# A change to a kernel

A Trainium2 kernel in raw Bass. Each change is traced through the code before it is run; then its result is given, and at the end why.

## The kernel

This version passes the check below. Parts that the changes do not touch are left out, as marked.

~~~python
from contextlib import ExitStack
import concourse.bass as bass
from concourse import mybir
P = 128
G = 4
R = 16
NRBF = 20
HIGH, MID, LOW = range(3)
STACK = [(HIGH, HIGH), (HIGH, MID), (HIGH, LOW), (MID, HIGH), (MID, MID), (LOW, HIGH)]
ONES = len(STACK) * NRBF
KF = ONES + 3
WORDS = (KF + 1) // 2
# ... lines 13 to 24 left out
I32 = mybir.dt.int32
def ceil_to(n, m):
    return (n + m - 1) // m * m
def gnn_kernel(nc, x, src, dst, edge_attr, edge_type, edge_weight, w_in, w_f1, b_f1, w_f2, b_f2,
               w_o1, b_o1, w_o2, b_o2, w_rel, w_root, bias_rel, out):
    N = x.shape[0]
    E = src.shape[0]
    LAYERS = w_rel.shape[0]
    NB = -(-N // P)
    NBP = ceil_to(NB, G)
    TE = ceil_to(-(-E // P), 2 * G)
    T = ceil_to((E + (P - 1) * NB) // P, 4 * G)
    NG = TE // G
    FULL = E // (G * P)
    REST = E - FULL * G * P
    CHUNKS = next(d for d in range(-(-NG // P), NG + 1) if NG % d == 0)
    CR = NG // CHUNKS
# ... lines 42 to 47 stand in the diff
    def dram(name, shape, dt=F32):
        return nc.dram_tensor(name, shape, dt).ap()
    recs = dram("edges_by_dst_block", [E + P, REC])
# ... lines 51 to 58 stand in the diff
    def halves(e, count, group, peel_last=False):
        for h in range(2):
            group(0, h)
        with e.Fori(1, count - peel_last) as i:
            for h in range(2):
                group(i, h)
        if peel_last:
            for h in range(2):
                group(count - 1, h)
    def staggered(e, count, first, second):
# ... lines 69 to 75 stand in the diff
            second(i, 0)
        second(count - 1, 1)
    def pipeline(e, count, step):
# ... lines 79 to 85 stand in the diff
        step((i - 1, 1), (i, 0), (i, 1))
        step((i, 0), (i, 1), None)
        step((i, 1), None, None)
    taken = {}
    def unique(name):
        taken[name] = taken.get(name, 0) + 1
        return name if taken[name] == 1 else f"{name}_{taken[name]}"
    ctx = ExitStack()
    with ctx:
        def sb(name, shape, dt=F32, c=ctx):
# ... lines 96 to 103 stand in the diff
        onesf = sb("onesf", [P, P])
        onesb = sb("onesb", [P, P], BF16)
        before = sb("before", [P, P], BF16)
        notbefore = sb("notbefore", [P, P], BF16)
        maps = sb("maps", [P, T], I32)
        blk_d = sb("blk_d", [P, T])
        blk_s = sb("blk_s", [P, T])
        unsorted = sb("unsorted", [P, 1], I32)
        starts = sb("starts", [P, 2, NB])
        loc = sb("loc", [P, T])
        row = sb("row", [P, T])
        typ = sb("typ", [P, T])
# ... lines 116 to 122 stand in the diff
            _, values = nc.values_load_multi_w_load_instructions(
                maps[lane:lane + 1, bass.ds(first, count)], engines=[e.engine], min_val=0, max_val=most,
                skip_runtime_bounds_check_because="the tile maps are clamped to this range")
            return values
# ... lines 127 to 135 left out
        with ExitStack() as c:
# ... lines 137 to 157 left out
            s_pad, s_in, s_pool, s_v = sem("pads_set", c), sem("keys_loaded", c), sem("pool_consts", c), sem("dve_step", c)
            s_cnt, s_num, s_tend, s_tcol = sem("counted", c), sem("numbers", c), sem("tile_ends", c), sem("tile_ends_col", c)
# ... lines 160 to 167 left out
            with nc.Block() as block:
# ... lines 169 to 202 left out
                def _(e):
                    steps = [0]
                    def then_wait(ins):
                        steps[0] += 1
                        ins.then_inc(s_v, 1)
                        e.wait_ge(s_v, steps[0])
# ... lines 209 to 277 left out
                    for n in range(2):
                        blk = (blk_d, blk_s)[n]
                        for q in range(0, T, CH):
# ... lines 281 to 285 left out
                            then_wait(e.scalar_tensor_tensor(out=offs[:, :], in0=iotat[:, q:q + CH], scalar=float(P),
                                                             in1=ps_o[:, :], op0=ALU.mult, op1=ALU.add))
                            lane = 64 * n + 32
                            e.tensor_scalar(maps[lane:lane + 32, q:q + CH], offs[lane:lane + 32, :],
                                            float(E), None, ALU.min).then_inc(s_mapd, 1)
                            e.wait_ge(s_mapd, done)
                @block.tensor
                def _(e):
# ... lines 294 to 298 left out
                    for f in range(6):
                        for ch in range(CHUNKS):
# ... lines 301 to 303 left out
                            for k in range(G):
                                mm = e.transpose(ps_t[:, done % 2, k * CR:(k + 1) * CR], lanes[:, k, :],
                                                 identf[0:CR, 0:CR])
                            mm.then_inc(s_tr, 1)
                    e.wait_ge(s_cnt, 2 * NB)
                    for n in range(2):
                        e.matmul(ps_row[:, n, :], onesf[:, :], cnt[:, n, :], start=True, stop=True)
                        mm = e.matmul(ps_col[0:NB, n:n + 1], cnt[:, n, :], onesf[:, 0:1], start=True, stop=True)
                    mm.then_inc(s_num, 1)
                    e.wait_ge(s_tend, 1)
                    for n in range(2):
                        mm = e.matmul(ps_col[0:NB, 2 + n:3 + n], tend[0:1, n, :], onesf[0:1, 0:1], start=True, stop=True)
                    mm.then_inc(s_tcol, 1)
                    e.wait_ge(s_past, 1)
                    done = 0
                    for n in range(2):
                        for q in range(0, T, CH):
                            wait(e, s_mapd, done)
                            e.matmul(ps_b[:, :], onesb[0:NB, :], past[0:NB, n, q:q + CH], start=True, stop=True)
# ... lines 323 to 328 stand in the diff
        def rank_before(e, ranks, hot, at):
            e.matmul(ranks[:, :, :], before[:, :], hot[:, at:at + RG, :], start=False, stop=True,
# ... lines 331 to 338 left out
        with sorting, ExitStack() as c:
# ... lines 340 to 357 left out
            def split_act(e, g, h, tiles, first, stored, was):
                n = tiles
                e.wait_ge(*first)
# ... lines 361 to 366 left out
                ins.then_inc(s_hi, 1)
                settle(e)
                e.activation(rec[h][:, 0:n, WORDS:REC], aux[:, bass.ds(g * n, n), :], ACT.Copy).then_inc(s_rec, 1)
# ... lines 370 to 478 left out
                def _(e):
                    def by_group(i, h):
                        split_act(e, 2 * i + h, h, G, (s_f[h], 16 * (i + 1)), s_sc[h], i * (16 * G))
                    def wide(i, h):
                        last = WIDE > 1 and isinstance(i, int) and 2 * i + h == NG // WIDE - 1
                        split_act(e, 2 * i + h, h, WIDE * G, (s_f[h], 16 * (i + 1 + last)), s_out[h], 16 * i)
                    e.wait_ge(s_tail, 4)
                    out_of_order = e.value_load(unsorted[0:1, 0:1], min_val=0, max_val=P)
                    with e.If(out_of_order > 0):
                        halves(e, HALF_E, by_group)
                    with e.Else():
                        halves(e, HALF_E // WIDE, wide, peel_last=True)
# ... lines 491 to 521 left out
            hT = sb("hT", [P, G, P], c=c)
            left = sb("left", [P, G, P], c=c)
# ... lines 524 to 526 left out
            s_v, s_var, s_std = sem("dve_step", c), sem("variances_ready", c), sem("std_ready", c)
            s_hn, s_tr, s_hT, s_hf = sem("h_ready", c), sem("h_turned", c), sem("hT_ready", c), sem("hf_ready", c)
# ... lines 529 to 532 left out
                def _(e):
                    e.dma_start(win[:, :], w_in).then_inc(s_in, 16)
                    e.wait_ge(s_set, 1)
                    e.dma_start(xs[:, 0:NB - 1, :], x[0:(NB - 1) * P, :].rearrange("(m p) f -> p m f", p=P)).then_inc(s_in, 16)
                    e.dma_start(xs[0:LAST, NB - 1, :], x[(NB - 1) * P:N, :]).then_inc(s_in, 16)
                    e.wait_ge(s_in, 48)
                    e.dma_start(xpad.rearrange("(m p) f -> p m f", p=P), xs[:, :, :]).then_inc(s_out, 16)
                    e.wait_ge(s_out, 16)
# ... lines 541 to 555 left out
                    def then_wait(ins):
                        steps[0] += 1
                        ins.then_inc(s_v, 1)
                        e.wait_ge(s_v, steps[0])
# ... lines 560 to 580 left out
                def _(e):
                    e.wait_ge(s_var, 1)
                    e.activation(std[:, :], var[:, :], ACT.Sqrt).then_inc(s_std, 1)
                    for n in range(NBP // G):
                        e.wait_ge(s_tr, n + 1)
                        wait(e, s_hf, n)
                        e.activation(hT[:, :, :], ps_tr[:, :, :], ACT.Relu).then_inc(s_hT, 1)
                @block.tensor
                def _(e):
                    e.wait_ge(s_in, 48)
                    for n in range(NBP // G):
                        e.wait_ge(s_hn, n + 1)
                        wait(e, s_hT, n)
                        for k in range(G):
                            mm = e.transpose(ps_tr[:, k, :], hn[:, k, :], identf[:, :])
                        mm.then_inc(s_tr, 1)
                        e.wait_ge(s_hT, n + 1)
                        wait(e, s_sub, n)
                        for k in range(G):
                            mm = e.matmul(ps_hf[:, k, :], hT[:, k, :], win[:, :], start=True, stop=True)
                        mm.then_inc(s_hf, 1)
        with messages, ExitStack() as c:
# ... lines 603 to 649 left out
            with nc.Block() as block:
# ... lines 651 to 661 left out
                    def group(i, h):
                        g = 2 * i + h
                        wait(e, s_fp, g - 1)
                        wait(e, s_late, g - 1)
                        wait(e, s_key, g - 1)
                        wait(e, s_typ, g - 1)
                        first = tile_values(e, 32, g * G, E)
                        for k in range(G):
                            e.dma_start(rec[h][:, k, :], recs[bass.ds(first[k], P), :]).then_inc(s_rec[h], 16)
# ... lines 671 to 810 left out
                def _(e):
                    def step(last, this, coming):
# ... lines 813 to 837 left out
                        if this:
# ... lines 839 to 848 left out
                            mm.then_inc(s_g, 1)
# ... lines 850 to 855 left out
                            mm.then_inc(s_c, 1)
                        if coming:
# ... lines 858 to 861 left out
                            mm.then_inc(s_np, 1)
                    hf_rows = hf[:, :, :, :].rearrange("p b t f -> p (b t f)")
                    e.wait_ge(s_w, 64)
# ... lines 865 to 868 left out
                def _(e):
                    def group(i, h):
                        g = 2 * i + h
                        e.wait_ge(s_m, g + 1)
                        e.wait_ge(s_src, g + 1)
                        e.wait_ge(s_pos, g + 1)
                        settle(e)
                        for k in range(G):
                            e.indirect_dma_start(
                                out=msgs, out_offset=bass.IndirectOffsetOnAxis(ap=pos[h][:, k:k + 1], axis=0),
                                in_=msg[h][:, k, :], in_offset=None, bounds_check=E - 1, oob_is_err=False)\
                             .then_inc(s_msg[h], 16)
# ... lines 881 to 888 stand in the diff
        with ExitStack() as c:
            L = 2 * G
            HALF_L = T // (2 * L)
            msg = [sb(f"msg{h}", [P, L, MSG], c=c) for h in range(2)]
            here = [sb(f"here{h}", [P, L], c=c) for h in range(2)]
            nodes = [sb(f"nodes{h}", [P, L, P], c=c) for h in range(2)]
# ... lines 895 to 900 stand in the diff
                first = tile_values(e, 96, g * L + part * G, E)
                wait(e, s_prod, 2 * (g - 1) - 1 + part)
                for k in range(G):
                    e.dma_start(msg[h][:, part * G + k, :], msgs[bass.ds(first[k], P), :]).then_inc(s_msg[h], 16)
            with nc.Block() as block:
                @block.sync
                def _(e):
                    halves(e, HALF_L, lambda i, h: load(e, i, h, 0))
                @block.scalar
                def _(e):
                    halves(e, HALF_L, lambda i, h: load(e, i, h, 1))
                @block.vector
                def _(e):
                    def step(last, this, coming):
# ... lines 915 to 917 left out
                        def add(part):
                            if last:
                                block16 = tile_values(e, 64, g0 * L + part * G, R * (NB - 1))
# ... lines 921 to 923 left out
                        if this:
# ... lines 925 to 928 left out
                            e.tensor_tensor(here[h][:, :], msg[h][:, :, P], blk_s[:, bass.ds(g * L, L)], ALU.subtract)\
                             .then_inc(s_here, 1)
                            e.wait_ge(s_here, g + 1)
                            for part in range(2):
                                tiles = slice(part * G, (part + 1) * G)
                                e.tensor_tensor(nodes[h][:, tiles, :], over_groups(iota[:, 0:P], P),
# ... lines 935 to 942 stand in the diff
                    def group(i, h):
                        g = 2 * i + h
                        for part in range(2):
                            e.wait_ge(s_nodes, 2 * g + part + 1)
                            wait(e, s_add, (g - 2) * L + (part + 1) * G)
                            for k in range(part * G, (part + 1) * G):
                                mm = e.matmul(ps_a[h][:, k, :], msg[h][:, k, 0:P], nodes[h][:, k, :], start=True, stop=True)
                            mm.then_inc(s_prod, 1)
                    halves(e, HALF_L, group)
# ... lines 952 to 954 left out
        with ExitStack() as c:
# ... lines 956 to 970 left out
            s_w, s_half = sem("weights_loaded", c), sem("half_set", c)
            s_x = [sem(f"x_loaded{h}", c) for h in range(2)]
            s_st = [sem(f"x1_stored{h}", c) for h in range(2)]
            s_vp, s_abs, s_exp, s_log, s_pos = sem("product1", c), sem("abs", c), sem("exp", c), sem("log", c), sem("positive", c)
            s_act, s_op, s_v, s_x1, s_c = sem("softplus_ready", c), sem("product2", c), sem("dve_step", c), sem("x1_ready", c), sem("centered", c)
            s_sq, s_var, s_std = sem("squared", c), sem("variances_ready", c), sem("std_ready", c)
            with nc.Block() as block:
                NGR = NBP // G
                def normalise(e, n):
# ... lines 980 to 983 left out
                    wait(e, s_st[h], 16 * (n // 2))
# ... lines 985 to 1020 left out
                def _(e):
                    e.wait_ge(s_w, 64)
                    e.wait_ge(s_half, 1)
                    for n in range(NGR):
                        e.wait_ge(s_vp, n + 1)
                        wait(e, s_act, n)
                        e.activation(soft[:, :], ps_v[:, :], ACT.Abs, bias=bo1[:, 0:1]).then_inc(s_abs, 1)
# ... lines 1028 to 1030 left out
                        e.activation(soft[:, :], soft[:, :], ACT.Ln, scale=0.5, bias=half[:, 0:1]).then_inc(s_log, 1)
# ... lines 1032 to 1034 left out
                def _(e):
                    e.wait_ge(s_w, 64)
                    for n in range(NGR + 1):
# ... lines 1038 to 1042 left out
                        if n:
                            e.wait_ge(s_act, n)
                            wait(e, s_v, n - 1)
                            for k in range(G):
                                mm = e.matmul(ps_o[:, k, :], act[:, k * P:(k + 1) * P], wo2[:, :], start=True, stop=True)
                            mm.then_inc(s_op, 1)
                @block.vector
                def _(e):
                    e.memset(half[:, :], 0.5).then_inc(s_half, 1)
                    e.wait_ge(s_w, 64)
                    e.wait_ge(s_half, 1)
                    for n in range(NGR + 1):
                        if n < NGR:
# ... lines 1056 to 1058 left out
                            e.tensor_scalar(act[:, :], ps_v[:, :], bo1[:, 0:1], 0.0, ALU.add, ALU.max).then_inc(s_pos, 1)
                            e.wait_ge(s_pos, n + 1)
                            e.wait_ge(s_log, n + 1)
                            e.tensor_tensor(act[:, :], act[:, :], soft[:, :], ALU.add).then_inc(s_act, 1)
                        if n:
                            normalise(e, n - 1)
                    e.wait_ge(s_sq, 2 * NGR)
# ... lines 1066 to 1160 stand in the diff
                            for q in range(4):
                                wait(e, (s_yv, s_ya)[q % 2], 2 * n - 1 + q // 2)
# ... lines 1163 to 1177 stand in the diff
                    hott = [sb(f"hott{h}", [P, G, R], BF16, c) for h in range(2)]
                    pick = sb("pick", [P, G, 3, R], c=c)
                    weight = sb("weight", [P, G], c=c)
                    ps_n = psum("ps_n", [P, G, P], BF16, c)
                    ps_i = psum("ps_i", [P, G, 3, R], c=c)
                    s_v, s_inv, s_node, s_hott = sem("dve_step", c), sem("inverse_ready", c), sem("dst_hot", c), sem("type_hot", c)
                    s_np, s_nT, s_ip, s_pick, s_wgt = (sem("dst_hot_turned", c), sem("dst_hotT_copied", c), sem("inverse_rows", c),
# ... lines 1185 to 1192 stand in the diff
                            wait(e, s_got[h], (16 * G) * i)
                            settle(e)
                            e.activation(idx[h][:, :], row[:, bass.ds(g * G, G)], ACT.Copy).then_inc(s_idx, 1)
                            if layer == 0:
                                e.wait_ge(s_np, g + 1)
                                wait(e, s_ip, g - 1)
# ... lines 1199 to 1209 stand in the diff
                    def _(e):
                        def group(i, h):
                            g = 2 * i + h
                            n = 2 * (T0 + i) + h
                            e.wait_ge(s_idx, n + 1)
                            wait(e, s_prod, n - 1)
                            settle(e)
                            for k in range(G):
                                e.indirect_dma_start(
                                    out=got[h][:, k, :], out_offset=None, in_=yrows,
                                    in_offset=bass.IndirectOffsetOnAxis(ap=idx[h][:, k:k + 1], axis=0),
                                    bounds_check=NB * P * R - 1, oob_is_err=False).then_inc(s_got[h], 16)
                        halves(e, HALF_T, group)
                    @block.vector
                    def _(e):
                        def build(i, h):
                            n = 2 * (T0 + i) + h
                            wait(e, s_prod, n - 1)
                            for k in range(G):
                                tile = bass.ds((2 * i + h) * G + k, 1)
                                ins = e.tensor_scalar(hotw[h][:, k, :], iota[:, 0:P], loc[:, tile], wgt[:, tile],
                                                      ALU.is_equal, ALU.mult)
                            ins.then_inc(s_hot, 1)
                        def add(i, h):
                            n = 2 * (T0 + i) + h
# ... lines 1235 to 1241 stand in the diff
                                g = 2 * i + h
                                e.wait_ge(s_ip, g + 1)
                                wait(e, s_wgt, g)
                                e.wait_ge(s_hott, g + 1)
                                e.tensor_tensor(pick[:, :, :, :], ps_i[:, :, :, :],
                                                hott[h][:, :, :].unsqueeze(2).broadcast_to([P, G, 3, R]), ALU.mult)\
# ... lines 1248 to 1259 left out
                            if this:
# ... lines 1261 to 1263 left out
                                e.tensor_reduce(weight[:, :], pick[:, :, :, :].rearrange("p k t r -> p k (t r)"),
                                                AX, ALU.add).then_inc(s_wgt, 1)
# ... lines 1266 to 1270 left out
                            if last:
                                add(*last)
                        if layer == 0:
                            steps = [0]
                            def then_wait(ins):
# ... lines 1276 to 1281 stand in the diff
                            then_wait(e.tensor_copy(inv3[:, :, 0, :], blocks))
                            then_wait(e.tensor_tensor(blocks, blocks, inv3[:, :, 0, :], ALU.subtract))
                            then_wait(e.tensor_copy(inv3[:, :, 1, :], blocks))
                            e.tensor_tensor(inv3[:, :, 2, :], blocks, inv3[:, :, 1, :], ALU.subtract).then_inc(s_inv, 1)
                            pipeline(e, HALF_T, step)
# ... lines 1287 to 1289 left out
                    def _(e):
                        def group(i, h):
                            n = 2 * (T0 + i) + h
                            e.wait_ge(s_hot, n + 1)
                            e.wait_ge(s_got[h], (16 * G) * (i + 1))
                            wait(e, s_add, (n - 1) * G)
# ... lines 1296 to 1301 stand in the diff
                                g1 = 2 * i1 + h1
                                e.wait_ge(s_node, g1 + 1)
                                wait(e, s_nT, g1)
                                for k in range(G):
                                    mm = e.transpose(ps_n[:, k, :], node[h1][:, k, :], identb[:, :])
                                mm.then_inc(s_np, 1)
                                block16 = tile_values(e, 0, g1 * G, R * (NB - 1))
                            if this:
                                group(*this)
                            if coming:
                                e.wait_ge(s_nT, g1 + 1)
                                wait(e, s_pick, g1)
                                for k in range(G):
# ... lines 1315 to 1326 stand in the diff
            ps_t = [psum(f"ps_t{h}", [P, G, P], c=c) for h in range(2)]
            s_x = [sem(f"x1_loaded{h}", c) for h in range(2)]
            s_out = [sem(f"out_stored{h}", c) for h in range(2)]
            s_tr, s_res = sem("sums_turned", c), sem("result_ready", c)
            NGR = NBP // G
            with nc.Block() as block:
                @block.sync
                def _(e):
# ... lines 1335 to 1352 left out
                def _(e):
                    for n in range(NGR):
                        h = n % 2
                        e.wait_ge(s_tr, n + 1)
                        e.wait_ge(s_x[h], 16 * (n // 2 + 1))
                        wait(e, s_out[h], 16 * (n // 2))
                        e.tensor_tensor(res[h][:, :, :], ps_t[h][:, :, :], x1[h][:, :, :], ALU.add).then_inc(s_res, 1)
                @block.tensor
                def _(e):
                    for n in range(NGR):
# ... lines 1363 to 1369 stand in the diff
        'L0_gnn_b_out2', 'L1_gnn_W', 'L1_gnn_root', 'L1_gnn_bias']
def kernel(**inputs):
# ... lines 1372 to 1377 left out
    for name in _INS:
        a = _np.ascontiguousarray(inputs[name])
        arrays[f"in_{name}_dram"] = a
        args.append(nc.dram_tensor(f"in_{name}_dram", a.shape, _mybir.dt.from_np(a.dtype), kind="ExternalInput").ap())
    args.append(nc.dram_tensor("out_0_dram", inputs["x"].shape, _mybir.dt.float32, kind="ExternalOutput").ap())
# ... lines 1383 to 1385 left out
~~~

## The check

Each version is built for the chip and then run in the instruction-level simulator with its race detector on. The run must end, and the outputs must be finite and agree with the reference within bounds. A version can fail by a data race, a semaphore race, a deadlock, NaN or inf, wrong values, a read of memory that it has not written, or a refusal by the build. The simulator fills memory that was never written with NaN and refuses most reads of bytes that still belong to an earlier tile. The race detector takes semaphore waits and drains, with what follows from them, as order. Queue order serves between TensorE's matmuls and transposes, except in the row-tile case below; on another engine it does not order a compute instruction's write after an earlier compute instruction's read, whatever the distance. It also counts as data races, when nothing orders them, two engines on one PSUM bank and 32-partition quadrant, reads included; two matmuls from different row tiles of one tiling mode into one bank and quadrant; and two Pool instructions in which different Q7 cores both read or both write the same 16 partitions, the cores being counted from each operand's start partition. A wait on an engine's compute instruction covers its earlier compute instructions. Most reads of SBUF or PSUM bytes last written under another tensor's name are refused, padding included.

## Change 1, to the kernel above

~~~diff
--- before.py
+++ after.py
@@ -42,6 +42,9 @@
     HALF_E, HALF_T = TE // (2 * G), T // (2 * G)
     LAST = N - (NB - 1) * P
     WIDE = 4 if HALF_E % 4 == 0 and HALF_E // 4 > 2 else 1
+    QUARTERS = R * P // 512
+    NR = P // QUARTERS
+    GROUPS = T // G
     CH = 440 if T % 440 == 0 else T // 4
     assert NB * G <= 512 and T % CH == 0 and CH <= 512 and E + P < AHEAD
     assert REST % G == 0 and REST > 0 and FULL == NG - 1
@@ -51,8 +54,7 @@
     msgs = dram("messages_by_src_block", [E + P, MSG])
     xpad = dram("x_padded", [NBP * P, P])
     x1d = dram("x_after_layer0", [NBP * P, P])
-    ytab = dram("relation_products", [NB * P, R * P])
-    yrows = ytab.rearrange("n (r f) -> (n r) f", r=R)
+    ytabs = [dram(f"relation_products{n}", [(NB + 1) * P, R * P]) for n in range(2)]
     def wait(e, s, value):
         if not isinstance(value, int) or value > 0:
             e.wait_ge(s, value)
@@ -69,7 +71,11 @@
         first(0, 0)
         first(0, 1)
         second(0, 0)
-        with e.Fori(1, count) as i:
+        first(1, 0)
+        second(0, 1)
+        first(1, 1)
+        second(1, 0)
+        with e.Fori(2, count) as i:
             first(i, 0)
             second(i - 1, 1)
             first(i, 1)
@@ -79,7 +85,9 @@
         step(None, None, (0, 0))
         step(None, (0, 0), (0, 1))
         step((0, 0), (0, 1), (1, 0))
-        with e.Fori(1, count - 1) as i:
+        step((0, 1), (1, 0), (1, 1))
+        step((1, 0), (1, 1), (2, 0))
+        with e.Fori(2, count - 1) as i:
             step((i - 1, 1), (i, 0), (i, 1))
             step((i, 0), (i, 1), (i + 1, 0))
         i = count - 1
@@ -96,8 +104,16 @@
             return c.enter_context(nc.sbuf_tensor(unique(name), shape, dt))
         def psum(name, shape, dt=F32, c=ctx):
             return c.enter_context(nc.psum_tensor(unique(name), shape, dt))
+        counted = []
         def sem(name, c=ctx):
-            return c.enter_context(nc.semaphore(unique(name)))
+            counted.append(c.enter_context(nc.semaphore(unique(name))))
+            return counted[-1]
+        def clear(sems):
+            with nc.Block() as block:
+                @block.gpsimd
+                def _(e):
+                    for s in sems:
+                        e.sem_clear(s)
         iota = sb("iota", [P, 160])
         identf = sb("identf", [P, P])
         identb = sb("identb", [P, P], BF16)
@@ -116,7 +132,7 @@
         counts = sb("counts", [P, NB * R])
         wgt = sb("wgt", [P, T])
         s_passed = {eng.engine: sem(f"passed_{n}") for n, eng in
-                    enumerate((nc.vector, nc.scalar, nc.tensor, nc.gpsimd))}
+                    enumerate((nc.vector, nc.scalar, nc.tensor, nc.gpsimd, nc.sync))}
         def settle(e):
             e.sem_inc(s_passed[e.engine], 1)
         def tile_values(e, lane, first, most, count=G):
@@ -323,6 +339,7 @@
                             e.matmul(ps_o[:, :], slackb[0:NB, n, :], past[0:NB, n, q:q + CH], start=True, stop=True)\
                              .then_inc(s_map, 1)
                             done += 1
+        clear(counted[len(s_passed):])
         def rank_start(e, ranks, n):
             e.matmul(ranks[:, :, :], onesf[0:1, :], starts[0:1, n, :].unsqueeze(1).broadcast_to([1, RG, NB]),
                      start=True, stop=True, skip_group_check=True)
@@ -881,8 +898,13 @@
                     halves(e, HALF_T, group)
                     for h in range(2):
                         e.wait_ge(s_msg[h], HALF_T * 16 * G)
-        acc = sb("acc", [P, NBP * P])
-        def add_tile(e, g, k, block16, sums, s_add):
+        acc = sb("acc", [P, (NBP + 1) * P])
+        wl = sb("wl", [P, R * P])
+        wr = sb("wr", [P, P])
+        bl = sb("bl", [P, 1])
+        parts = sb("parts", [P, GROUPS, 2], I32)
+        behind = sb("behind", [P, 1], I32)
+        def add_tile(e, g, k, block16, sums, s_add, acc=acc):
             wait(e, s_add, g * G + k)
             at = acc[:, bass.ds(block16[k] * (P // R), P)]
             e.tensor_tensor(at, at, sums[:, k, :], ALU.add).then_inc(s_add, 1)
@@ -895,6 +917,13 @@
             ps_a = [psum(f"ps_a{h}", [P, L, P], c=c) for h in range(2)]
             s_msg = [sem(f"messages_loaded{h}", c) for h in range(2)]
             s_acc, s_here, s_nodes = sem("sums_cleared", c), sem("local_src", c), sem("src_hot", c)
+            s_v = sem("dve_step", c)
+            ones = sb("ones", [P, GROUPS], c=c)
+            final = sb("final", [P, GROUPS], c=c)
+            through = sb("through", [P, GROUPS], c=c)
+            parti = sb("parti", [P, GROUPS], I32, c)
+            blockf = sb("blockf", [P, GROUPS], c=c)
+            spare = sb("spare", [P, GROUPS], c=c)
             s_prod, s_add = sem("sums_ready", c), sem("sums_added", c)
             def load(e, i, h, part):
                 g = 2 * i + h
@@ -935,8 +964,28 @@
                                                 over_width(here[h][:, tiles], P), ALU.is_equal).then_inc(s_nodes, 1)
                         for part in range(2):
                             add(part)
+                    steps = [0]
+                    def then_wait(ins):
+                        steps[0] += 1
+                        ins.then_inc(s_v, 1)
+                        e.wait_ge(s_v, steps[0])
                     e.memset(acc[:, :], 0.0).then_inc(s_acc, 1)
                     e.wait_ge(s_acc, 1)
+                    e.memset(ones[:, :], 1.0)
+                    e.memset(final[:, 0:1], 0.0)
+                    then_wait(e.tensor_scalar(final[:, 1:GROUPS],
+                                              blk_d[:, :].rearrange("p (g k) -> p g k", k=G)[:, 0:GROUPS - 1, 0],
+                                              float(QUARTERS) / P, None, ALU.mult))
+                    then_wait(e.tensor_tensor_scan(through[:, :], ones[:, :], final[:, :], 0.0, ALU.add, ALU.min))
+                    then_wait(e.tensor_scalar(behind[:, :], through[:, GROUPS - 1:GROUPS], float(QUARTERS * (NB - 1)), None, ALU.is_lt))
+                    then_wait(e.tensor_scalar(through[:, :], through[:, :], -1.0, None, ALU.add))
+                    then_wait(e.tensor_copy(parti[:, :], through[:, :]))
+                    then_wait(e.tensor_scalar(parti[:, :], parti[:, :], 2, None, ALU.arith_shift_right))
+                    then_wait(e.tensor_copy(blockf[:, :], parti[:, :]))
+                    e.scalar_tensor_tensor(out=parts[:, :, 1], in0=blockf[:, :], scalar=-float(QUARTERS),
+                                           in1=through[:, :], op0=ALU.mult, op1=ALU.add)
+                    then_wait(e.tensor_scalar(spare[:, :], blockf[:, :], 0.0, float(NB + 1), ALU.is_lt, ALU.mult))
+                    then_wait(e.tensor_tensor(parts[:, :, 0], blockf[:, :], spare[:, :], ALU.add))
                     pipeline(e, HALF_L, step)
                 @block.tensor
                 def _(e):
@@ -1066,95 +1115,124 @@
                     e.tensor_scalar(var[:, :], var[:, :], 1.0 / P, EPS, ALU.mult, ALU.add).then_inc(s_var, 1)
                     e.wait_ge(s_std, 1)
                     e.reciprocal(rstd[:, :], var[:, :])
-        s_w, s_st = sem("layer_weights_loaded"), [sem(f"products_stored{h}") for h in range(2)]
+        s_st = [sem(f"products_stored{h}") for h in range(2)]
         s_hn, s_tr, s_hT, s_rp, s_root = (sem("h_ready"), sem("h_turned"), sem("hT_ready"),
                                           sem("root_product"), sem("root_added"))
         s_yp, s_yv, s_ya = sem("products_ready"), sem("products_copied_dve"), sem("products_copied_act")
+        s_w = sem("layer_weights_loaded")
+        accs = [acc]
         s_idx, s_hot, s_prod, s_add = sem("indices_ready"), sem("weighted_hot"), sem("sums_ready"), sem("sums_added")
+        products = (*s_st, s_hn, s_tr, s_hT, s_rp, s_root, s_yp, s_yv, s_ya)
         for layer in range(LAYERS):
-            B0, T0 = layer * (NB // 2), layer * HALF_T
+            T0 = layer * HALF_T
+            acc, ytab = accs[layer % 2], ytabs[layer % 2]
+            yrows = ytab[0:NB * P, :].rearrange("n (r f) -> (n r) f", r=R)
             with (normed if layer == 0 else ExitStack()), ExitStack() as c:
-                wl = sb("wl", [P, R * P], c=c)
-                wr = sb("wr", [P, P], c=c)
-                bl = sb("bl", [P, 1], c=c)
                 hn = [sb(f"hn{h}", [P, P], c=c) for h in range(2)]
                 hT = [sb(f"hT{h}", [P, P], c=c) for h in range(2)]
                 yst = [sb(f"yst{h}", [P, R * P], c=c) for h in range(2)]
                 ps_t = [psum(f"ps_t{h}", [P, P], c=c) for h in range(2)]
                 ps_r = [psum(f"ps_r{h}", [P, P], c=c) for h in range(2)]
                 ps_y = [psum(f"ps_y{q}", [P, 512], c=c) for q in range(4)]
+                def load_weights(e, layer):
+                    e.dma_start(wl[:, :].rearrange("i (r o) -> i r o", r=R), w_rel[layer].rearrange("r i o -> i r o"))\
+                     .then_inc(s_w, 16)
+                    e.dma_start(wr[:, :], w_root[layer]).then_inc(s_w, 16)
+                    e.dma_start(bl[:, :], bias_rel[layer].rearrange("(f a) -> f a", a=1)).then_inc(s_w, 16)
+                def all_or_last(e, every, last):
+                    if layer == 0:
+                        every()
+                        return
+                    left = e.value_load(behind[0:1, 0:1], min_val=0, max_val=1)
+                    with e.If(left > 0):
+                        every()
+                    with e.Else():
+                        last()
                 with nc.Block() as block:
                     @block.sync
                     def _(e):
-                        e.dma_start(wl[:, :].rearrange("i (r o) -> i r o", r=R), w_rel[layer].rearrange("r i o -> i r o"))\
-                         .then_inc(s_w, 16)
-                        e.dma_start(wr[:, :], w_root[layer]).then_inc(s_w, 16)
-                        e.dma_start(bl[:, :], bias_rel[layer].rearrange("(f a) -> f a", a=1)).then_inc(s_w, 16)
-                        def group(i, h):
-                            m = 2 * i + h
-                            n = 2 * (B0 + i) + h
+                        if layer == 0:
+                            load_weights(e, 0)
+                        def group(i, h, m=None):
+                            n = 2 * i + h
+                            m = n if m is None else m
                             e.wait_ge(s_yv, 2 * (n + 1))
                             e.wait_ge(s_ya, 2 * (n + 1))
                             e.dma_start(ytab[bass.ds(m * P, P), :], yst[h][:, :]).then_inc(s_st[h], 16)
-                        halves(e, NB // 2, group)
-                        for h in range(2):
-                            e.wait_ge(s_st[h], 16 * (B0 + NB // 2))
+                        def every():
+                            halves(e, NB // 2, group)
+                            for h in range(2):
+                                e.wait_ge(s_st[h], 16 * (NB // 2))
+                        def last():
+                            group(0, 0, NB - 1)
+                            e.wait_ge(s_st[0], 16)
+                        all_or_last(e, every, last)
                     @block.vector
                     def _(e):
-                        def first_half(i, h):
-                            m = 2 * i + h
-                            n = 2 * (B0 + i) + h
+                        def first_half(i, h, m=None):
+                            n = 2 * i + h
+                            m = n if m is None else m
                             if layer == 0:
-                                wait(e, s_tr, m - 1)
+                                wait(e, s_tr, n - 1)
                                 e.tensor_scalar(hn[h][:, :], hx_rows[:, bass.ds(m * P, P)], rstd[:, bass.ds(m, 1)], None,
                                                 ALU.mult).then_inc(s_hn, 1)
-                        def second_half(i, h):
-                            m = 2 * i + h
-                            n = 2 * (B0 + i) + h
-                            wait(e, s_st[h], 16 * (B0 + i))
+                        def second_half(i, h, m=None):
+                            n = 2 * i + h
+                            m = n if m is None else m
+                            wait(e, s_st[h], 16 * i)
                             for q in (0, 2):
                                 e.wait_ge(s_yp, 4 * n + q + 1)
                                 e.tensor_copy(yst[h][:, q * 512:(q + 1) * 512], ps_y[q][:, :]).then_inc(s_yv, 1)
                         hx_rows = hx[:, :, :].rearrange("p m f -> p (m f)")
-                        staggered(e, NB // 2, first_half, second_half)
+                        def every():
+                            staggered(e, NB // 2, first_half, second_half)
+                        def last():
+                            first_half(0, 0, NB - 1)
+                            second_half(0, 0, NB - 1)
+                        all_or_last(e, every, last)
                     @block.scalar
                     def _(e):
-                        def first_half(i, h):
-                            m = 2 * i + h
-                            n = 2 * (B0 + i) + h
+                        def first_half(i, h, m=None):
+                            n = 2 * i + h
+                            m = n if m is None else m
                             wait(e, s_yp, 4 * (n - 1))
                             if layer == 0:
-                                e.wait_ge(s_tr, m + 1)
+                                e.wait_ge(s_tr, n + 1)
                                 e.activation(hT[h][:, :], ps_t[h][:, :], ACT.Relu).then_inc(s_hT, 1)
                             else:
                                 settle(e)
-                                e.activation(hT[h][:, :], acc[:, bass.ds(m * P, P)], ACT.Relu).then_inc(s_hT, 1)
-                        def second_half(i, h):
-                            m = 2 * i + h
-                            n = 2 * (B0 + i) + h
+                                e.activation(hT[h][:, :], accs[1 - layer % 2][:, bass.ds(m * P, P)], ACT.Relu).then_inc(s_hT, 1)
+                        def second_half(i, h, m=None):
+                            n = 2 * i + h
+                            m = n if m is None else m
                             e.wait_ge(s_rp, n + 1)
                             e.wait_ge(s_hT, n + 1)
                             settle(e)
                             e.activation(acc[:, bass.ds(m * P, P)], ps_r[h][:, :], ACT.Identity, bias=bl[:, 0:1])\
                              .then_inc(s_root, 1)
-                            wait(e, s_st[h], 16 * (B0 + i))
+                            wait(e, s_st[h], 16 * i)
                             for q in (1, 3):
                                 e.wait_ge(s_yp, 4 * n + q + 1)
                                 e.activation(yst[h][:, q * 512:(q + 1) * 512], ps_y[q][:, :], ACT.Copy).then_inc(s_ya, 1)
                         e.wait_ge(s_w, 48 * (layer + 1))
-                        staggered(e, NB // 2, first_half, second_half)
+                        def every():
+                            staggered(e, NB // 2, first_half, second_half)
+                        def last():
+                            first_half(0, 0, NB - 1)
+                            second_half(0, 0, NB - 1)
+                        all_or_last(e, every, last)
                     @block.tensor
                     def _(e):
-                        def first_half(i, h):
-                            m = 2 * i + h
-                            n = 2 * (B0 + i) + h
+                        def first_half(i, h, m=None):
+                            n = 2 * i + h
+                            m = n if m is None else m
                             if layer == 0:
-                                e.wait_ge(s_hn, m + 1)
-                                wait(e, s_hT, m - 1)
+                                e.wait_ge(s_hn, n + 1)
+                                wait(e, s_hT, n - 1)
                                 e.transpose(ps_t[h][:, :], hn[h][:, :], identf[:, :]).then_inc(s_tr, 1)
-                        def second_half(i, h):
-                            m = 2 * i + h
-                            n = 2 * (B0 + i) + h
+                        def second_half(i, h, m=None):
+                            n = 2 * i + h
+                            m = n if m is None else m
                             e.wait_ge(s_hT, n + 1)
                             wait(e, s_root, n - 1)
                             e.matmul(ps_r[h][:, :], wr[:, :], hT[h][:, :], start=True, stop=True).then_inc(s_rp, 1)
@@ -1163,15 +1241,39 @@
                                 e.matmul(ps_y[q][:, :], hT[h][:, :], wl[:, q * 512:(q + 1) * 512], start=True, stop=True)\
                                  .then_inc(s_yp, 1)
                         e.wait_ge(s_w, 48 * (layer + 1))
-                        staggered(e, NB // 2, first_half, second_half)
+                        def every():
+                            staggered(e, NB // 2, first_half, second_half)
+                        def last():
+                            first_half(0, 0, NB - 1)
+                            second_half(0, 0, NB - 1)
+                        all_or_last(e, every, last)
+                clear(products)
+            ahead = layer < LAYERS - 1
             with ExitStack() as c:
+                if layer == 0:
+                    accs.append(sb("acc_odd", [P, (NBP + 1) * P]))
+                if ahead:
+                    anext, ynext = accs[1 - layer % 2], ytabs[1 - layer % 2]
+                    hT = [sb(f"hT{h}", [P, P], c=c) for h in range(2)]
+                    yst = [sb(f"yst{h}", [P, 512], c=c) for h in range(2)]
+                    ps_y = [psum(f"ps_y{h}", [P, 512], c=c) for h in range(2)]
+                    ps_r = [psum(f"ps_r{h}", [P, NR], c=c) for h in range(2)]
+                def part_of(e, g):
+                    flat = parts[0:1, :, :].rearrange("p g n -> p (g n)")
+                    values = []
+                    for n, most in enumerate((NB, QUARTERS - 1)):
+                        _, (value,) = nc.values_load_multi_w_load_instructions(
+                            flat[:, bass.ds(2 * g + n, 1)], engines=[e.engine], min_val=0, max_val=most,
+                            skip_runtime_bounds_check_because="the parts are numbered within this range")
+                        values.append(value)
+                    return values
                 idx = [sb(f"idx{h}", [P, G], I32, c) for h in range(2)]
                 got = [sb(f"got{h}", [P, G, P], c=c) for h in range(2)]
                 hotw = [sb(f"hotw{h}", [P, G, P], c=c) for h in range(2)]
                 ps_a = [psum(f"ps_a{h}", [P, G, P], c=c) for h in range(2)]
                 s_got = [sem(f"rows_gathered{h}", c) for h in range(2)]
                 if layer == 0:
-                    inv = sb("inv", [P, NB * R], c=c)
+                    inv = counts
                     inv3 = sb("inv3", [P, NB, 3, R], BF16, c)
                     node = [sb(f"node{h}", [P, G, P], BF16, c) for h in range(2)]
                     nodeT = [sb(f"nodeT{h}", [P, G, P], BF16, c) for h in range(2)]
@@ -1185,8 +1287,41 @@
                                                        sem("inverse_picked", c), sem("weights_ready", c))
                     s_kept = sem("weights_kept", c)
                 with nc.Block() as block:
+                    @block.sync
+                    def _(e):
+                        def group(i, h):
+                            g = 2 * i + h
+                            m, quarter = part_of(e, g)
+                            e.wait_ge(s_ya, g + 1)
+                            settle(e)
+                            wait(e, s_st[0], 16 * g)
+                            settle(e)
+                            e.dma_start(ynext[bass.ds(m * P, P), bass.ds(quarter * 512, 512)], yst[h][:, :]).then_inc(s_st[0], 16)
+                        if ahead:
+                            load_weights(e, layer + 1)
+                            halves(e, HALF_T, group)
+                            e.wait_ge(s_st[0], 16 * GROUPS)
                     @block.scalar
                     def _(e):
+                        def next_part(i, h):
+                            g, n = 2 * i + h, 2 * (T0 + i) + h
+                            m, _ = part_of(e, g)
+                            wait(e, s_add, (n - 1) * G)
+                            wait(e, s_yp, g - 1)
+                            settle(e)
+                            e.activation(hT[h][:, :], acc[:, bass.ds(m * P, P)], ACT.Relu).then_inc(s_hT, 1)
+                        def second(i, h):
+                            g = 2 * i + h
+                            if not ahead:
+                                return
+                            m, quarter = part_of(e, g)
+                            e.wait_ge(s_yp, g + 1)
+                            wait(e, s_st[0], 16 * (g - 1))
+                            e.activation(yst[h][:, :], ps_y[h][:, :], ACT.Copy).then_inc(s_ya, 1)
+                            wait(e, s_root, g)
+                            settle(e)
+                            e.activation(anext[:, bass.ds(m * P + quarter * NR, NR)], ps_r[h][:, :], ACT.Identity,
+                                         bias=bl[:, 0:1]).then_inc(s_root, 1)
                         def group(i, h):
                             g = 2 * i + h
                             n = 2 * (T0 + i) + h
@@ -1199,11 +1334,14 @@
                                 e.activation(nodeT[h][:, :, :], ps_n[:, :, :], ACT.Copy).then_inc(s_nT, 1)
                                 if not (isinstance(g, int) and g == 0):
                                     keep_weights(g - 1)
+                            if ahead:
+                                next_part(i, h)
                         def keep_weights(g):
                             e.wait_ge(s_wgt, g + 1)
                             settle(e)
                             e.activation(wgt[:, bass.ds(g * G, G)], weight[:, :], ACT.Copy).then_inc(s_kept, 1)
-                        halves(e, HALF_T, group)
+                        e.wait_ge(s_w, 48 * (layer + 2 if ahead else LAYERS))
+                        staggered(e, HALF_T, group, second)
                         if layer == 0:
                             keep_weights(2 * HALF_T - 1)
                     @block.gpsimd
@@ -1235,7 +1373,7 @@
                             e.wait_ge(s_prod, n + 1)
                             block16 = tile_values(e, 0, (2 * i + h) * G, R * (NB - 1))
                             for k in range(G):
-                                add_tile(e, n, k, block16, ps_a[h], s_add)
+                                add_tile(e, n, k, block16, ps_a[h], s_add, acc)
                         def step(last, this, coming):
                             if this:
                                 i, h = this
@@ -1276,6 +1414,7 @@
                                 steps[0] += 1
                                 ins.then_inc(s_v, 1)
                                 e.wait_ge(s_v, steps[0])
+                            then_wait(e.memset(accs[1][:, :], 0.0))
                             then_wait(e.tensor_scalar(inv[:, :], counts[:, :], 1.0, None, ALU.max))
                             then_wait(e.reciprocal(inv[:, :], inv[:, :]))
                             blocks = inv[:, :].rearrange("p (b r) -> p b r", r=R)
@@ -1296,6 +1435,15 @@
                             for k in range(G):
                                 mm = e.matmul(ps_a[h][:, k, :], got[h][:, k, :], hotw[h][:, k, :], start=True, stop=True)
                             mm.then_inc(s_prod, 1)
+                            if ahead:
+                                g = 2 * i + h
+                                _, quarter = part_of(e, g)
+                                e.wait_ge(s_hT, g + 1)
+                                wait(e, s_ya, g - 1)
+                                wait(e, s_root, g - 1)
+                                e.matmul(ps_r[h][:, :], wr[:, :], hT[h][:, bass.ds(quarter * NR, NR)], start=True, stop=True)
+                                e.matmul(ps_y[h][:, :], hT[h][:, :], wl[:, bass.ds(quarter * 512, 512)], start=True, stop=True)\
+                                 .then_inc(s_yp, 1)
                         def step(last, this, coming):
                             if coming:
                                 i1, h1 = coming
@@ -1315,12 +1463,15 @@
                                     mm = e.matmul(ps_i[:, k, :, :].rearrange("p t r -> p (t r)"), nodeT[h1][:, k, :],
                                                   inv_rows[:, bass.ds(block16[k] * 3, 3 * R)], start=True, stop=True)
                                 mm.then_inc(s_ip, 1)
+                        e.wait_ge(s_w, 48 * (layer + 2 if ahead else LAYERS))
                         if layer == 0:
                             inv_rows = inv3[:, :, :, :].rearrange("p b t r -> p (b t r)")
                             e.wait_ge(s_inv, 1)
                             pipeline(e, HALF_T, step)
                         else:
                             halves(e, HALF_T, group)
+                if ahead:
+                    clear(products)
         with ExitStack() as c:
             x1 = [sb(f"x1_{h}", [P, G, P], c=c) for h in range(2)]
             res = [sb(f"res{h}", [P, G, P], c=c) for h in range(2)]
@@ -1363,7 +1514,7 @@
                         wait(e, s_res, n - 1)
                         for k in range(G):
                             b = n * G + k
-                            mm = e.transpose(ps_t[n % 2][:, k, :], acc[:, b * P:(b + 1) * P], identf[:, :])
+                            mm = e.transpose(ps_t[n % 2][:, k, :], accs[(LAYERS - 1) % 2][:, b * P:(b + 1) * P], identf[:, :])
                         mm.then_inc(s_tr, 1)
 _INS = ['x', 'src', 'dst', 'edge_attr_20', 'edge_type_16', 'edge_weight', 'L0_gnn_W_in2f', 'L0_gnn_W_filt1',
         'L0_gnn_b_filt1', 'L0_gnn_W_filt2', 'L0_gnn_b_filt2', 'L0_gnn_W_out1', 'L0_gnn_b_out1', 'L0_gnn_W_out2',
~~~

### Trace

1. Hunks in order.
- `QUARTERS`=4, `NR`=32, `GROUPS`=T/4.
- Two `ytabs`, each with a spare block NB.
- `staggered` and `pipeline` peel one more trip.
- `counted` and `clear`; `s_passed` gains sync; `clear(counted[...])` after the first phase.
- `acc` grows one block; `wl`, `wr`, `bl`, `parts`, `behind` become kernel-long.
- Source-sum phase: `s_v`, six scratch tiles, a VectorE chain writing `parts` and `behind`.
- Products phase: counts restart per layer, `all_or_last`, `clear(products)`.
- Aggregation phase: `acc_odd`, second `hT`/`yst`/`ps_y`/`ps_r`, `part_of`, `inv = counts`, a sync program, `next_part`, `second`, two matmuls, a memset of `accs[1]`.
- The final transpose reads `accs[(LAYERS - 1) % 2]`.

2. Peeling. The added `staggered` lines equal the body at i=1: first(1,0), second(0,1), first(1,1), second(1,0). The added `pipeline` lines also equal its body at i=1. Trips 0 and 1 now carry Python ints, so `wait` skips every value ≤ 0 there, such as `wait(e, s_st[0], 16 * (g - 1))` at g=0,1. Loop values start at g=3 (second(1,1) inside `Fori(2, ...)`), all non-negative.

3. VectorE chain in the source-sum phase. The lines are:
`e.memset(ones[:, :], 1.0)`, `e.memset(final[:, 0:1], 0.0)`, `then_wait(e.tensor_scalar(final[:, 1:GROUPS], ...))`, then the scan.
Do the unsignalled memsets race with the scan? The wait on s_v=1 is on a later VectorE instruction and covers both. The writes to `final` column 0 and columns 1.. are disjoint.
`behind` reads `through` (s_v=3 waited) before `through` is rewritten.
The unsignalled `scalar_tensor_tensor` writes `parts[:, :, 1]`, the odd words. The next instruction reads `blockf` and writes `spare`, with no overlap. Its wait covers the odd-word write, and the even words come after that.
Legality: the fp32→I32 copy carries exact integers. The shift runs I32 to I32. All inputs start at partition 0.

4. Values. `acc` is addressed at `block16 * (P // R)` = block·128, and `blk_s` is subtracted from a node id, so `blk_d` holds 128·block.
final[g] = 4·block of the first tile of group g−1. through[g] = min(through[g−1]+1, final[g]), so through[0] = min(1,0) = 0.
After −1, part −1 gives block −1 by `arith_shift_right`. Then quarter = 4−1 = 3 and m = −1+NB+1 = NB, the spare block. Both lie inside the bounds (NB, 3).
Otherwise part ≤ 4b−1, so m ≤ b−1, a block whose tiles all lie in groups ≤ g−2. Parts rise by at most 1, so none is skipped. Repeats recompute the same values.
`behind` is 0 only when through reaches 4(NB−1), which means blocks 0..NB−2 are done; `last` does NB−1. Otherwise `every` redoes everything. The clamping of padded tiles in `blk_d` is left out.

5. Spare block reads. For early groups `next_part` reads `acc[:, NB*P...]`. In layer 0, `acc` is `accs[0]`, fully set by `e.memset(acc[:, :], 0.0)` at its new width. No NaN enters there, and spare results land in `ytabs` rows ≥ NB·P, which `yrows` slices away.

6. Is `next_part`'s read of `acc` ordered against VectorE's adds? `wait(e, s_add, (n - 1) * G)` covers the adds of groups ≤ g−2, which are the last writers of block m by step 4.
Unordered adds of groups g−1 and g hit blocks ≥ b > m, or at most NB−1 when m=NB. These are disjoint bytes. `wait(e, s_yp, g - 1)` frees `hT[h]` from group g−2's matmuls.

7. `anext` = `accs[1]`: VectorE's memset against ScalarE's write in `second`. The memset precedes the instruction that increments `s_inv`. TensorE waits `s_inv` ≥ 1 before its pipeline, its matmul increments `s_yp`, and `second` waits `s_yp` ≥ g+1. The chain orders them. Repeated writes to one slice are closed by `wait(e, s_root, g)`.

8. PSUM in the layer-0 aggregation phase.
`ps_a` 2×2 KiB: two banks. `ps_n`: 1 KiB. `ps_i`: 768 B. `ps_y`: two banks. `ps_r`: 2×128 B.
With one bank per tensor that is 8, exactly the eight banks. The products phase takes 2+2+4 = 8 in the passing version with 512 B tensors on different engines, consistent with a bank each.
`ps_r[h]` and `ps_y[h]` are rewritten after `s_root` ≥ g−1 and `s_ya` ≥ g−1, which are ScalarE's reads of group g−2. The `ps_r` matmul has no increment, but the later `s_yp` covers it. The Trainium skill, "TensorE: Matmul & The Clock Gate", states that matmuls complete in program order. The stationary `hT[h][:, :]` is static; only moving operands take dynamic slices.

9. `s_st[0]` as a single counter for both halves. Sync waits `s_st[0]` ≥ 16g before issuing store g, so one store is in flight.
ScalarE in second(g) waits ≥ 16(g−1), which is store g−2, the last reader of `yst[h]`. Can partial increments of different stores meet it? The Trainium skill, "DMA: Bandwidth & Descriptors", warns of this for two DMAs in flight on one semaphore. Store g−1 is issued only after sync saw 16(g−1), so the value is reached by stores 0..g−2 alone. Repeated DRAM destinations are serialised by the same wait.

10. Deadlock trace.
ScalarE order: group0, group1, second0, group2, second1, and so on. group(g) needs `s_np` ≥ g+1, `s_wgt` ≥ g, `s_add` ≥ 4(g−1) and `s_yp` ≥ g−1.
TensorE step (this g−1, coming g): transposes g, group(g−1), then `s_nT` ≥ g+1. group(g−1) needs `s_hT` ≥ g from ScalarE's group(g−1), and `s_ya`, `s_root` ≥ g−2 from second(g−3), both earlier in ScalarE's order. nodeT(g) precedes `next_part(g)`, so `s_nT` arrives.
The adds of g−2 need `s_prod` ≥ g−1, given before TensorE's `s_hT` wait. With `add(*last)` at the end of VectorE's step (last g−2, this g−1, coming g), `s_wgt` ≥ g comes earlier in that step. Its coming part is partly left out.
second(g) needs store g−2, which needs second(g−2) and the stores before it. No cycle appears.

11. Weights. With `s_w` at 48 after layer 0's products, the aggregation loads layer 1 and waits for 96, a full total. Layer 1's products wait 48·2 = 96, already met, and the last aggregation waits 48·LAYERS. The overwrite of `wl` follows a block end, as does each `clear`.

12. Products at layer 1. Semaphores were cleared, so n=0 counts apply: `s_yv`, `s_ya` ≥ 2, `s_st[0]` ≥ 16. `hT` reads `accs[0]` and the root term goes to `accs[1]`. `hx_rows` is only a view there. All engines branch on the same `behind`.

13. Remaining places. `inv = counts` makes the max in place; at layer 0 only, and `counts` has no later printed reader. `acc_odd` is entered on `ctx` after `normed` closes and before the scoped tiles. SBUF grows by a second accumulator plus about 8.5 KiB of long-lived weights and the scratch tiles; N is not printed, so the total cannot be formed. The semaphores in the first `clear` belong to a closed scope, so any reuse starts from zero.

14. Weighing. No printed line shows a certain fault. The riskiest new access is ScalarE's read of `acc` block m beside VectorE's adds, closed by `wait(e, s_add, (n - 1) * G)` with m ≤ b−1. Next is the shared `s_st[0]`, closed by sync's `wait(e, s_st[0], 16 * g)`. The open risks are SBUF space and the full PSUM. The forecast is a pass.

Verdict before the run: it passes the check (chance of passing: 57 in 100).

### Result

The version passed the check.

## Why change 1 passed

A near version failed with a data race:

~~~text
PsumBankConflict: PSUM bank conflict (core 0): PE WRITE(ps_r) and the earlier Activation READ(ps_r) both use PSUM bank 2, partitions 0-31, and nothing orders them: the earlier instruction is Activation instruction #8607 and engine PE is only synchronized with Activation instructions through #8605.
Prior Instruction I-7636 : ACT Activation out=[dt.float32@acc_odd_set:R[Activation_tmp_7634][[12928, 128], [1, 32]]] in=[dt.float32@ps_r_set:[[64, 128], [1, 32]], dt.float32@bl_set:[[1, 128], [1, 1]], 1, 0] func=ActivationFunctionType.Identity  update:S[next_root_added]++1
[cut]
~~~

From that version to this one (the hunks that bear on the fault; 7 others are left out):

~~~diff
--- before.py
+++ after.py
@@ -1247,8 +1258,5 @@
                     yst = [sb(f"yst{h}", [P, 512], c=c) for h in range(2)]
                     ps_y = [psum(f"ps_y{h}", [P, 512], c=c) for h in range(2)]
-                    ps_r = psum("ps_r", [P, 2, NR], c=c)
-                    s_hT, s_yp, s_root, s_ya = (sem("next_hT_ready", c), sem("next_products", c), sem("next_root_added", c),
-                                                sem("next_products_copied", c))
-                    s_st = sem("next_products_stored", c)
+                    ps_r = [psum(f"ps_r{h}", [P, NR], c=c) for h in range(2)]
                 def part_of(e, g):
                     flat = parts[0:1, :, :].rearrange("p g n -> p (g n)")
@@ -1307,9 +1317,9 @@
                             m, quarter = part_of(e, g)
                             e.wait_ge(s_yp, g + 1)
-                            wait(e, s_st, 16 * (g - 1))
+                            wait(e, s_st[0], 16 * (g - 1))
                             e.activation(yst[h][:, :], ps_y[h][:, :], ACT.Copy).then_inc(s_ya, 1)
                             wait(e, s_root, g)
                             settle(e)
-                            e.activation(anext[:, bass.ds(m * P + quarter * NR, NR)], ps_r[:, h, :], ACT.Identity,
+                            e.activation(anext[:, bass.ds(m * P + quarter * NR, NR)], ps_r[h][:, :], ACT.Identity,
                                          bias=bl[:, 0:1]).then_inc(s_root, 1)
                         def group(i, h):
@@ -1432,5 +1442,5 @@
                                 wait(e, s_ya, g - 1)
                                 wait(e, s_root, g - 1)
-                                e.matmul(ps_r[:, h, :], wr[:, :], hT[h][:, bass.ds(quarter * NR, NR)], start=True, stop=True)
+                                e.matmul(ps_r[h][:, :], wr[:, :], hT[h][:, bass.ds(quarter * NR, NR)], start=True, stop=True)
                                 e.matmul(ps_y[h][:, :], hT[h][:, :], wl[:, bass.ds(quarter * 512, 512)], start=True, stop=True)\
                                  .then_inc(s_yp, 1)
~~~

The tightest place is the layer-ahead root product in the aggregation phase. TensorE writes `ps_r` for group g while ScalarE's `second` may still be reading the product of group g−1. TensorE's `wait(e, s_root, g - 1)` covers the reads of groups 0..g−2 only.

In the near version both halves lived in one tensor, `psum("ps_r", [P, 2, NR], c=c)`: 64 fp32 per partition, the row step of 64 in the message, inside one bank. The message names a PE write and an earlier Activation read of `ps_r` in bank 2, partitions 0-31. The read is the `Identity` activation into `acc_odd` that increments `next_root_added`. PE is synchronized only through #8605 and the read is #8607. The pair is likely matmul g into half h and the read of group g−1 in the other half.

The rule is in the Trainium skill, "PSUM — Partial Sum Buffer": two engines on one bank and quadrant collide even at different addresses, giving an error status and wrong data on the chip. Message and skill page agree.

This version has `ps_r = [psum(f"ps_r{h}", [P, NR], c=c) for h in range(2)]`. The last reader of `ps_r[h]` is group g−2, which the wait covers. The passing kernel's products phase was protected the same way: two `ps_r` tensors and `wait(e, s_root, n - 1)`. That split alone: not run.

The trace in hindsight. Step 8 decided it: two `ps_r` tensors, eight PSUM tensors (2+1+1+2+2), and `s_root` ≥ g−1 covering group g−2.

Step 8's bank per tensor was inferred from the passing products phase, not from a printed line. Step 4 inferred the scale of `blk_d` and left padded tiles to left-out lines. Step 10 rested on a partly left-out VectorE step. Step 13 could not form the SBUF total. The pass settles SBUF space, PSUM space, the absence of a deadlock and the part numbering for the check's inputs. Step 14 ranked the `acc` read and `s_st[0]` riskiest, while the near failure lay at `ps_r`.

To carry over. When a change double-buffers a small matmul output in PSUM and TensorE waits only for the reader two groups back, check that the two halves do not share a bank and quadrant, for example as separate tensors. Two slices of one tensor that fits within a bank need a wait on the immediately preceding read where they share a 32-partition quadrant.
